# A change to a kernel

A Trainium2 kernel in Tile for eight cores. Each change is traced through the code before it is run; then its result is given, and at the end why.

## The inputs

From the reference program:

~~~python
kernel_name = 'mk_prb_d1_jaxref_r4_21e582'
~~~

The reference program's inputs, by name, type and shape, before any split over the cores:

~~~text
L0_attn_x: bfloat16 [4, 1024, 256]
L0_attn_Wq: bfloat16 [256, 256]
L0_attn_bq: bfloat16 [256]
L0_attn_Wk: bfloat16 [256, 256]
L0_attn_bk: bfloat16 [256]
L0_attn_Wv: bfloat16 [256, 256]
L0_attn_bv: bfloat16 [256]
L0_attn_Wo: bfloat16 [256, 256]
L0_attn_bo: bfloat16 [256]
L0_ffn_Wr: bfloat16 [256, 8]
L0_ffn_W1: bfloat16 [8, 256, 1024]
L0_ffn_b1: bfloat16 [8, 1024]
L0_ffn_W2: bfloat16 [8, 1024, 256]
L0_ffn_b2: bfloat16 [8, 256]
~~~

## The kernel

This version passes the check below.

~~~python
from collections import deque
import numpy as np
import ml_dtypes
from contextlib import ExitStack
from concourse import mybir
import concourse.bass as bass
F32 = mybir.dt.float32
BF = mybir.dt.bfloat16
I32 = mybir.dt.int32
U32 = mybir.dt.uint32
ACT = mybir.ActivationFunctionType
ALU = mybir.AluOpType
AX = mybir.AxisListType
ET = mybir.EngineType
GROUPS = [list(range(8))]
ALL8 = ("core_a", "core_b", "hbm")
GELU_AT = 47
N_A = 56
BOUND = (70.0 * 16.0) ** 2
def input_shard_spec():
    return {
        "L0_ffn_W1": (ALL8, None, None),
        "L0_ffn_b1": (ALL8, None),
        "L0_ffn_W2": (ALL8, None, None),
        "L0_ffn_b2": (ALL8, None),
    }
def _constants():
    b = ml_dtypes.bfloat16
    p = np.arange(128)
    ident = np.eye(128)
    upper = (p[:, None] < p[None, :]).astype(np.float32)
    iota = np.broadcast_to(p[None, :], (128, 128))
    perm = np.zeros((2, 128, 128))
    for a in range(2):
        for j in range(4):
            for i in range(16):
                perm[a, (2 * j + a) * 16 + i, 32 * j + i] = 1.0
    m = np.arange(32)
    blk = (p[:, None] // 16 == m[None, :] // 4).astype(np.float32)
    col = np.broadcast_to(np.arange(32)[None, :], (128, 32))
    row = np.broadcast_to(p[:, None], (128, 32))
    cb = np.concatenate([ident, upper, iota, perm[0], perm[1], blk, col, row], axis=1)
    cf = np.zeros((128, 96), np.float32)
    par = (p % 32) // 16
    quad = p // 32
    for a in range(2):
        cf[:, a] = par == a
        cf[:, 2 + a] = (par != a) & (p % 16 < 2)
        for s in range(2):
            cf[:, 4 + 2 * a + s] = (par == a) & (quad % 2 == s)
        for s in range(4):
            cf[:, 8 + 4 * a + s] = (par == a) & (quad == s)
    for k in range(5):
        cf[:, 16 + 7 * k:23 + 7 * k] = np.arange(1, 8)[None, :] * 2.0 ** (12 - 3 * k)
    inv = 1.0 / 10000.0 ** (np.arange(0, 16, 2, dtype=np.float32) / np.float32(16))
    fr = np.arange(1024, dtype=np.float32)[:, None] * inv[None, :]
    fr = np.repeat(fr, 2, axis=1).T
    cos = np.cos(fr)
    sin = np.sin(fr)
    sin[0::2] *= -1.0
    rope = np.stack([cos, sin], axis=1)
    rope = np.concatenate([rope, rope[:, :, :512]], axis=2)
    rope = np.tile(rope, (8, 1, 1))
    return cb.astype(b), cf, rope.astype(b)
def kernel(tc, ins, outs):
    nc = tc.nc
    V, S, P, T, D = nc.vector, nc.scalar, nc.gpsimd, nc.tensor, nc.sync
    x_all = ins["L0_attn_x"][:, :, :].flatten_outer_dims()
    cb_np, cf_np, rope_np = _constants()
    cb_d = nc.inline_tensor(cb_np, name="k_cb")
    cf_d = nc.inline_tensor(cf_np, name="k_cf")
    rope_d = nc.inline_tensor(rope_np, name="k_rope")
    pid = D.partition_id()
    half = pid % 2
    NOSYNC = mybir.DependencyInfo(mybir.DependencyClass.NoSync, mybir.DependencyReason.DATA)
    with ExitStack() as es:
        sb = es.enter_context(tc.sbuf_pool(name="sb", bufs=1))
        wk = es.enter_context(tc.sbuf_pool(name="wk", bufs=3))
        nmp = es.enter_context(tc.sbuf_pool(name="nm", bufs=1))
        pp = es.enter_context(tc.sbuf_pool(name="pp", bufs=8))
        dr = es.enter_context(tc.tile_pool(name="dr", bufs=1, space=bass.MemoryType.DRAM))
        psS = es.enter_context(tc.psum_pool(name="psS", bufs=2))
        psA = es.enter_context(tc.psum_pool(name="psA", bufs=1))
        psM = es.enter_context(tc.psum_pool(name="psM", bufs=2))
        psC = es.enter_context(tc.psum_pool(name="psC", bufs=1))
        x8 = sb.tile([128, 8, 256], BF, name="x8")
        cb = sb.tile([128, 768], BF, name="cb")
        ident, upper, iota = cb[:, 0:128], cb[:, 128:256], cb[:, 256:384]
        perm = [cb[:, 384:512], cb[:, 512:640]]
        blk = cb[:, 640:672]
        wr = sb.tile([128, 2, 8], BF, name="wr")
        W = {nm: sb.tile([128, 2, 256], BF, name="w_" + nm) for nm in ("Wq", "Wk", "Wv")}
        WS = {nm: sb.tile([128, 2, 256], BF, name="ws_" + nm) for nm in ("Wq", "Wk")}
        brow = sb.tile([3, 256], BF, name="brow")
        brs = sb.tile([3, 256], BF, name="brs")
        rope = sb.tile([128, 2, 1024], BF, name="rope")
        cf = sb.tile([128, 96], F32, name="cf")
        bos = sb.tile([1, 2, 256], BF, name="bos")
        wo = sb.tile([128, 2, 256], BF, name="wo")
        w1 = sb.tile([128, 2, 1024], BF, name="w1")
        w2 = sb.tile([128, 8, 256], BF, name="w2")
        b1h = sb.tile([128, 8], BF, name="b1h")
        mhalf = sb.tile([128, 4], F32, name="mhalf")
        ones = sb.tile([128, 128], BF, name="ones")
        mv = sb.tile([128, 8, 2], F32, name="mv")
        rstd = sb.tile([128, 8], F32, name="rstd")
        nmr = sb.tile([128, 8], F32, name="nmr")
        xn = sb.tile([128, 8, 256], BF, name="xn")
        xnT = sb.tile([128, 2, 1024], BF, name="xnT")
        xT = sb.tile([128, 2, 512], BF, name="xT")
        warm = sb.tile([128, 2], F32, name="warm")
        bc = sb.tile([128, 2, 6], F32, name="bc")
        bvs = sb.tile([128, 2], BF, name="bvs")
        a2a_i = sb.tile([128, 8, 12], F32, name="a2a_i")
        a2a_o = sb.tile([128, 8, 12], F32, name="a2a_o")
        pay = sb.tile([128, 32, 7], BF, name="pay")
        one64 = sb.tile([128, 64], F32, name="one64")
        vv = sb.tile([128, 8, 16, 32], BF, name="vv")
        dense = dr.tile([4096, 256], BF, name="dense")
        z = sb.tile([128, 2048], BF, name="z")
        mxc = sb.tile([128, 2], F32, name="mxc")
        def wload(eng, tile, nm):
            eng.dma_start(out=tile[:], in_=ins[nm][:, :].rearrange("(c p) n -> p c n", p=128))
        def swap_pairs(copy, dst, src):
            a = src.rearrange("p (n two) -> p n two", two=2)
            o = dst.rearrange("p (n two) -> p n two", two=2)
            for i in range(2):
                copy(o[:, :, i], a[:, :, 1 - i])
        def flat(t):
            return t[:].rearrange("p c n -> p (c n)")
        def bn(t):
            st = wk.tile([128, 6], F32, name="st")
            V.bn_stats(st[:], x8[:, t, :])
            return st
        def aggr(t, st):
            V.bn_aggr(mv[:, t, :], st[:])
        def inv_std(hh):
            ve = wk.tile([128, 4], F32, name="ve")
            sl = slice(4 * hh, 4 * hh + 4)
            V.tensor_scalar(ve[:], mv[:, sl, 1], 1e-5, None, op0=ALU.add)
            P.tensor_tensor(rstd[:, sl], ve[:], mhalf[:], op=ALU.pow)
        def stats(hh):
            ts = range(4 * hh, 4 * hh + 4)
            prev = None
            for t in ts:
                st = bn(t)
                if prev is not None:
                    aggr(t - 1, prev)
                prev = st
            aggr(4 * hh + 3, prev)
            inv_std(hh)
        def neg_mean(hh, eng):
            sl = slice(4 * hh, 4 * hh + 4)
            if eng is V:
                V.scalar_tensor_tensor(nmr[:, sl], in0=mv[:, sl, 0], scalar=-1.0, in1=rstd[:, sl], op0=ALU.mult, op1=ALU.mult)
            else:
                P.tensor_tensor(nmr[:, sl], mv[:, sl, 0], rstd[:, sl], op=ALU.mult)
                P.tensor_scalar(nmr[:, sl], nmr[:, sl], -1.0, None, op0=ALU.mult)
        def xnorm(t, eng):
            eng.tensor_scalar(xn[:, t, :], x8[:, t, :], rstd[:, t:t + 1], nmr[:, t:t + 1], op0=ALU.mult, op1=ALU.add)
        def transposes(pool, tag, src, t0, copies):
            pt = pool.tile([128, 2, 512], BF, name=tag)
            for t in range(4):
                for c in range(2):
                    T.transpose(pt[:, c, 128 * t:128 * t + 128], src[:, t0 + t, 128 * c:128 * c + 128], ident)
            for c, copy in enumerate(copies):
                copy(c, pt)
        order = es.enter_context(ExitStack())
        order.enter_context(tc.manual_schedule(engines={ET.DVE, ET.Pool, ET.Activation, ET.SP}))
        if True:
            S.dma_start(out=cb[:, 0:736], in_=cb_d[:, :])
            D.dma_start(out=x8[:, 0:4, :], in_=x_all[bass.ds(pid * 512, 512), :].rearrange("(t p) d -> p t d", p=128))
            S.dma_start(out=wr[:], in_=ins["L0_ffn_Wr"][:, :].rearrange("(c p) e -> p c e", p=128))
            wload(S, W["Wq"], "L0_attn_Wq")
            wload(S, W["Wk"], "L0_attn_Wk")
            for i, nm in enumerate(("bq", "bk", "bv")):
                D.dma_start(out=brow[i:i + 1, :], in_=ins["L0_attn_" + nm][:].rearrange("(o n) -> o n", o=1))
            V.memset(warm[:], 0.0)
            P.memset(mhalf[:], -0.5)
            P.memset(ones[:], 1.0)
            P.memset(mxc[:], 0.0)
            P.memset(one64[:], 1.0)
            P.memset(z[:], 0.0)
            P.memset(vv[:, :, :, 16:32], 1.0)
            S.activation(warm[:, 0:1], warm[:, 1:2], ACT.Exp)
            D.dma_start(out=rope[:], in_=rope_d[:, :, bass.ds(half * 512, 1024)])
            D.dma_start(out=cf[:], in_=cf_d[:, :])
            D.dma_start(out=x8[:, 4:8, :], in_=x_all[bass.ds((pid // 2) * 1024 + (1 - half) * 512, 512), :].rearrange("(t p) d -> p t d", p=128))
            wload(D, W["Wv"], "L0_attn_Wv")
            D.dma_start(out=b1h[:], in_=ins["L0_ffn_b1"][0, :].rearrange("(p c) -> p c", p=128))
            D.dma_start(out=bos[:, 0, :], in_=ins["L0_attn_bo"][:].rearrange("(o n) -> o n", o=1))
            D.dma_start(out=bos[:, 1, :], in_=ins["L0_ffn_b2"][:, :])
            wload(D, wo, "L0_attn_Wo")
            D.dma_start(out=w1[:], in_=ins["L0_ffn_W1"][0, :, :].rearrange("(c p) n -> p c n", p=128))
            D.dma_start(out=w2[:], in_=ins["L0_ffn_W2"][0, :, :].rearrange("(p c) n -> p c n", p=128))
            swap_pairs(P.tensor_copy, brs[:], brow[:])
            transposes(psS, "s", x8, 0, [lambda c, pt: S.copy(xT[:], pt[:])])
            stats(0)
            swap_pairs(S.copy, flat(WS["Wq"]), flat(W["Wq"]))
            lg = psC.tile([128, 5, 8], F32, name="c")
            for t in range(4):
                for c in range(2):
                    T.matmul(lg[:, t, :], lhsT=xT[:, c, 128 * t:128 * t + 128], rhs=wr[:, c, :], start=(c == 0), stop=(c == 1))
            for c in range(2):
                T.matmul(lg[:, 4, :], lhsT=ones[:], rhs=wr[:, c, :], start=(c == 0), stop=(c == 1))
            bps = psM.tile([128, 2, 6], F32, name="m")
            for t in range(2):
                T.matmul(bps[:, t, 0:3], lhsT=brow[:, 128 * t:128 * t + 128], rhs=ident[0:3, 0:3], start=True, stop=True)
                T.matmul(bps[:, t, 3:6], lhsT=brs[:, 128 * t:128 * t + 128], rhs=ident[0:3, 0:3], start=True, stop=True)
            b48 = [128, 4, 8]
            b84 = [128, 8, 4]
            csum = wk.tile([128, 1, 8], F32, name="csum")
            lo = sb.tile([128, 4, 8], F32, name="lo")
            mx = wk.tile([128, 4], F32, name="mx")
            sm = wk.tile([128, 4], F32, name="sm")
            rc = wk.tile([128, 4], F32, name="rc")
            ex = sb.tile([128, 4, 8], F32, name="ex")
            V.tensor_copy(csum[:], lg[:, 4:5, :])
            V.tensor_tensor(lo[:], csum[:].to_broadcast(b48), mv[:, 0:4, 0:1].to_broadcast(b48), op=ALU.mult)
            V.tensor_tensor(lo[:], lg[:, 0:4, :], lo[:], op=ALU.subtract)
            neg_mean(0, V)
            V.tensor_tensor(lo[:], lo[:], rstd[:, 0:4].unsqueeze(2).to_broadcast(b48), op=ALU.mult)
            P.tensor_copy(a2a_i[:, :, 4:8], rstd[:, 0:4].unsqueeze(1).to_broadcast(b84))
            P.tensor_copy(a2a_i[:, :, 8:12], nmr[:, 0:4].unsqueeze(1).to_broadcast(b84))
            xnorm(0, V)
            V.tensor_reduce(mx[:], lo[:], axis=AX.X, op=ALU.max)
            xnorm(1, V)
            V.tensor_tensor(lo[:], lo[:], mx[:].unsqueeze(2).to_broadcast(b48), op=ALU.subtract)
            S.activation(ex[:], lo[:], ACT.Exp)
            xnorm(2, V)
            xnorm(3, V)
            V.tensor_reduce(sm[:], ex[:], axis=AX.X, op=ALU.add)
            S.copy(bc[:], bps[:])
            swap_pairs(S.copy, flat(WS["Wk"]), flat(W["Wk"]))
            V.reciprocal(rc[:], sm[:])
            V.tensor_tensor(a2a_i[:, :, 0:4].rearrange("p e t -> p t e"), ex[:], rc[:].unsqueeze(2).to_broadcast(b48), op=ALU.mult)
            transposes(psS, "s", xn, 0, [lambda c, pt: S.copy(xnT[:, 0, 0:512], pt[:, 0, :]), lambda c, pt: V.tensor_copy(xnT[:, 1, 0:512], pt[:, 1, :])])
            with tc.collective(replica_groups=GROUPS, shared_outs=[a2a_o[:]], sems=1) as cc:
                (r,) = cc.sems
                inc = cc.remote_dma_broadcast_einops(a2a_o[:], a2a_i[:], remote_sem=r, rearrange="R p S f -> S p R f")
                cc.wait_inc(r, inc, acquire=[a2a_o[:]])
            stats(1)
            neg_mean(1, P)
            for t in range(4, 8):
                xnorm(t, P)
            for i in range(4):
                D.dma_start(out=dense[:].rearrange("(p q) d -> p (q d)", p=128)[:, i * 2048:(i + 1) * 2048], in_=z[:])
        def ns(g, qb):
            return 4 if g % 2 == 0 and qb == 0 else 2
        kg = [sb.tile([128, 1024], BF, name="kg%d" % g) for g in range(4)]
        qs = [sb.tile([128, ns(g, 0), 512], BF, name="qs%d" % g) for g in range(4)]
        qf = [sb.tile([128, 512], BF, name="qf%d" % t) for t in range(2)]
        kf = [sb.tile([128, 1024], BF, name="kf%d" % t) for t in range(2)]
        tt = {}
        def proj(nm, t, sl, pool, act=False):
            n = sl.stop - sl.start
            if pool is psS:
                pab = psS.tile([128, 2, 512], F32, name="s")
                pa, pb = pab[:, 0, 0:n], pab[:, 1, 0:n]
            elif n == 256:
                pab = psM.tile([128, 2, 256], F32, name="m")
                pa, pb = pab[:, 0, :], pab[:, 1, :]
            else:
                pa = psM.tile([128, 512], F32, name="m")[:]
                pb = psM.tile([128, 512], F32, name="m")[:]
            for wt, ps in ((W["W" + nm], pa), (WS["W" + nm], pb)):
                for c in range(2):
                    T.matmul(ps, lhsT=wt[:, c, 128 * t:128 * t + 128], rhs=xnT[:, c, sl], start=(c == 0), stop=(c == 1))
            t1 = wk.tile([128, 512], BF, name="t1")[:, 0:n]
            t2 = wk.tile([128, 512], BF, name="t2")[:, 0:n]
            i = "qkv".index(nm)
            tt[nm] = (t1, t2)
            for k, (ps, to) in enumerate(((pa, t1), (pb, t2))):
                bias = bc[:, t, 3 * k + i:3 * k + i + 1]
                if act:
                    S.activation(to, ps, ACT.Identity, bias=bias)
                    V.tensor_tensor(to, to, rope[:, k, sl], op=ALU.mult)
                else:
                    V.scalar_tensor_tensor(to, in0=ps, scalar=bias, in1=rope[:, k, sl], op0=ALU.add, op1=ALU.mult)
                yield
        def kproj(t, hh, pool, eng, act=False):
            sl = slice(512 * hh, 512 * hh + 512)
            yield from proj("k", t, sl, pool, act)
            t1, t2 = tt["k"]
            eng.tensor_tensor(kf[t][:, sl], t1, t2, op=ALU.add)
            for a in range(2):
                eng.tensor_scalar(kg[2 * t + a][:, sl], kf[t][:, sl], cf[:, a:a + 1], cf[:, 2 + a:3 + a], op0=ALU.mult, op1=ALU.add)
        def qproj(t, qb, pool, eng):
            sl = slice(256 * qb, 256 * qb + 256)
            yield from proj("q", t, sl, pool)
            t1, t2 = tt["q"]
            eng.tensor_tensor(qf[t][:, sl], t1, t2, op=ALU.add)
            for a in range(2):
                g = 2 * t + a
                for s in range(ns(g, qb)):
                    c = (8 + 4 * a + s) if ns(g, qb) == 4 else (4 + 2 * a + s)
                    if eng is V:
                        V.tensor_scalar(qs[g][:, s, sl], qf[t][:, sl], cf[:, c:c + 1], None, op0=ALU.mult)
                    else:
                        eng.tensor_scalar(qs[g][:, s, sl], qf[t][:, sl], cf[:, c:c + 1], cf[:, 95:96], op0=ALU.mult, op1=ALU.add)
        def vproj(k2):
            ps = psM.tile([128, 2, 256], F32, name="m")
            for i in range(2):
                for c in range(2):
                    T.matmul(ps[:, i, :], lhsT=xnT[:, c, 128 * (2 * k2 + i):128 * (2 * k2 + i) + 128], rhs=W["Wv"][:, c, :], start=(c == 0), stop=(c == 1))
            V.tensor_copy(vv[:, 2 * k2:2 * k2 + 2, :, 0:16], ps[:].rearrange("p k (h i) -> p k h i", h=16))
            yield
        queue = deque()
        def fill(n=1):
            while n > 0 and queue:
                if next(queue[0][1], queue) is queue:
                    queue.popleft()
                else:
                    n -= 1
        def ensure(*keys):
            while any(k == key for k, _ in queue for key in keys):
                fill()
        def run(g):
            for _ in g:
                pass
        oT = [[sb.tile([128, 2, 256], BF, name="oT%d%d" % (qb, t)) for t in range(2)] for qb in range(2)]
        shuf = [16 + i % 16 for i in range(32)]
        state = {"last": None, "acc": None, "n": 0}
        pend = deque()
        ALLU = [(0, 2 * t + a, kc) for t in range(2) for kc in range(8) for a in range(2)]
        ALLU += [(1, a, kc) for kc in range(8) for a in range(2)]
        ALLU += [(1, 2 + a, kc) for a in range(2) for kc in range(8)]
        def scores(qb, g, kc):
            ensure(("k", g // 2, kc // 4), ("q", g // 2, qb))
            s = psS.tile([128, 4, 256], F32, name="s")
            for b in range(2):
                lo_, hi_ = (0, 128) if ns(g, qb) == 4 else (64 * b, 64 * b + 64)
                sl = slice(2 * b, 2 * b + 2) if ns(g, qb) == 4 else slice(0, 2)
                T.matmul(s[:, 2 * b:2 * b + 2, :], lhsT=kg[g][lo_:hi_, 128 * kc:128 * kc + 128], rhs=qs[g][lo_:hi_, sl, 256 * qb:256 * qb + 256], start=True, stop=True)
            p = pp.tile([128, 4, 256], BF, name="p")
            state["last"] = S.activation(p[:], s[:], ACT.Exp, scale=0.0625)
            pend.append((qb, g, kc, p))
        def pv(redo=False):
            qb, g, kc, p = pend.popleft()
            ensure(("v", kc // 2))
            t, a = g // 2, g % 2
            if a == 0 and kc == 0 and not redo:
                state["acc"] = psA.tile([128, 2, 256], F32, name="acc")
            acc = state["acc"]
            for j in range(4):
                i = T.matmul(acc[32 * j:32 * j + 32, a, :], lhsT=vv[:, kc, 8 * t + 2 * j + a, :], rhs=p[:, j, :], start=(a == 0 and kc == 0), stop=(kc == 7), skip_group_check=True)
                if kc == 0 and a == 0:
                    state[j] = i
                if kc == 0 and a == 1:
                    tc.add_manual_dep(i.ins, state[j].ins.name, NOSYNC, reason="the bank's first write clears its flags")
            if kc == 7 and (qb, t) == (1, 1):
                ensure(*[k for k, _ in queue if k[0] == "n"])
                run(normalise(qb, t, acc, a, a + 1))
            elif kc == 7 and a == 1:
                g = normalise(qb, t, acc, 0, 2)
                if redo:
                    run(g)
                else:
                    ensure(*[k for k, _ in queue if k[0] == "n"])
                    next(g)
                    queue.append((("n", qb, t), g))
        def normalise(qb, t, acc, a0, a1):
            n = 256 * (a1 - a0)
            accs = nmp.tile([128, 512], F32, name="accs")
            rs = nmp.tile([128, 512], F32, name="rs")
            r32 = nmp.tile([128, 512], F32, name="r32")
            src = acc[:, a0:a1, :].rearrange("p a n -> p (a n)")
            if n == 512:
                V.tensor_copy(accs[:, 0:n], src)
                src = accs[:, 0:n]
                yield
            V.stream_shuffle(rs[:, 0:n], src, mask=shuf)
            yield
            for c in range(0, n, 128):
                V.reciprocal(r32[:, c:c + 128], rs[:, c:c + 128])
                yield
            V.tensor_tensor(oT[qb][t][:, a0:a1, :].rearrange("p a n -> p (a n)"), src, r32[:, 0:n], op=ALU.mult)
            yield
        def att(n=1, redo=False):
            for _ in range(n):
                if state["n"] == len(ALLU):
                    return
                scores(*ALLU[state["n"]])
                state["n"] += 1
                if len(pend) >= 4:
                    pv(redo)
                    pv(redo)
        def flush(redo=False):
            while pend:
                pv(redo)
        run(kproj(0, 0, psS, V, act=True))
        run(qproj(0, 0, psS, V))
        att(1)
        transposes(psM, "m", xn, 4, [lambda c, pt: S.copy(xnT[:, :, 512:1024], pt[:])])
        att(1)
        todo = (("v", 0), ("k", 0, 1), ("v", 1), ("q", 1, 0), ("v", 2), ("k", 1, 0), ("v", 3), ("k", 1, 1), ("q", 0, 1), ("q", 1, 1))
        for key in todo:
            if key[0] == "v":
                queue.append((key, vproj(key[1])))
            else:
                queue.append((key, (kproj if key[0] == "k" else qproj)(key[1], key[2], psM, P)))
        sc = sb.tile([128, 8, 4], F32, name="sc")
        V.tensor_copy(sc[:], a2a_o[:, :, 0:4])
        scv = sc[:].rearrange("p r t -> p (r t)")
        hi_i = sb.tile([128, 32], I32, name="hi_i")
        lo_i = sb.tile([128, 32], I32, name="lo_i")
        V.tensor_single_scalar(hi_i[:], scv.bitcast(I32), 15, op=ALU.logical_shift_right)
        V.tensor_single_scalar(lo_i[:], scv.bitcast(I32), 32760, op=ALU.bitwise_and)
        key1 = sb.tile([128, 32], F32, name="key1")
        V.tensor_copy(key1[:], hi_i[:])
        key2 = sb.tile([128, 32], F32, name="key2")
        V.tensor_copy(key2[:], lo_i[:])
        b732 = [128, 7, 32]
        def search(key, name, passes):
            thr = sb.tile([128, 1], F32, name=name)
            V.memset(thr[:], 0.0)
            for k in range(passes):
                st = cf[:, 16 + 7 * k:23 + 7 * k]
                ge = wk.tile(b732, BF, name="ge")
                V.scalar_tensor_tensor(ge[:], in0=key[:].unsqueeze(1).to_broadcast(b732), scalar=thr[:], in1=st.unsqueeze(2).to_broadcast(b732), op0=ALU.subtract, op1=ALU.is_ge)
                cnt = wk.tile([128, 7], BF, name="cnt")
                with nc.allow_low_precision("counts up to 32 are exact in bf16"):
                    V.tensor_reduce(cnt[:], ge[:], axis=AX.X, op=ALU.add)
                tot = psC.tile([128, 7], F32, name="c")
                T.matmul(tot[:], lhsT=ones[:], rhs=cnt[:], start=True, stop=True)
                fill()
                att(1)
                junk = wk.tile([128, 7], F32, name="junk")
                n = wk.tile([128, 1], F32, name="n")
                V.tensor_scalar(junk[:], tot[:], 1023.5, None, op0=ALU.is_ge, op1=ALU.add, accum_out=n[:])
                V.scalar_tensor_tensor(thr[:], in0=n[:], scalar=float(2 ** (12 - 3 * k)), in1=thr[:], op0=ALU.mult, op1=ALU.add)
                att(1)
            return thr
        pay3 = pay[:].rearrange("p (r t) k -> p r t k", r=8)
        P.tensor_copy(pay[:, :, 0], cb[:, 704:736])
        P.tensor_copy(pay[:, :, 1], cb[:, 672:704])
        P.tensor_copy(pay3[:, :, :, 2], a2a_o[:, :, 0:4])
        for k in range(2):
            src = a2a_o[:, :, 4 + 4 * k:8 + 4 * k]
            P.tensor_copy(pay3[:, :, :, 3 + 2 * k], src)
            P.tensor_tensor(pay3[:, :, :, 4 + 2 * k], src, pay3[:, :, :, 3 + 2 * k], op=ALU.subtract)
        h_t = search(key1, "h_t", 5)
        dlt = sb.tile([128, 32], F32, name="dlt")
        V.tensor_scalar(dlt[:], key1[:], h_t[:], 1.0, op0=ALU.subtract, op1=ALU.min)
        V.tensor_scalar(dlt[:], dlt[:], -1.0, 32768.0, op0=ALU.max, op1=ALU.mult)
        V.tensor_tensor(key2[:], key2[:], dlt[:], op=ALU.add)
        l_t = search(key2, "l_t", 4)
        ind = sb.tile([128, 2, 32], BF, name="ind")
        V.tensor_scalar(ind[:, 0, :], key2[:], l_t[:], None, op0=ALU.is_gt)
        V.tensor_scalar(ind[:, 1, :], key2[:], l_t[:], None, op0=ALU.is_equal)
        indf = ind[:].rearrange("p a c -> p (a c)")
        pf = psC.tile([128, 2, 64], F32, name="c")
        T.matmul(pf[:, 0, :], lhsT=upper, rhs=indf, start=True, stop=True)
        T.matmul(pf[:, 1, :], lhsT=ones[:], rhs=indf, start=True, stop=True)
        cs = sb.tile([128, 64], F32, name="cs")
        fill()
        att(2)
        V.tensor_tensor_scan(cs[:], one64[:], pf[:, 1, :], initial=0.0, op0=ALU.mult, op1=ALU.add)
        V.tensor_tensor(cs[:], cs[:], pf[:, 1, :], op=ALU.subtract)
        V.tensor_tensor(cs[:], cs[:], pf[:, 0, :], op=ALU.add)
        V.scalar_tensor_tensor(cs[:], in0=cs[:], scalar=-4096.0, in1=indf, op0=ALU.add, op1=ALU.mult)
        posi = sb.tile([128, 32], I32, name="posi")
        V.scalar_tensor_tensor(posi[:], in0=cs[:, 0:32], scalar=4096.0, in1=cs[:, 32:64], op0=ALU.add, op1=ALU.add)
        pl_i = sb.tile([128, 2, 32], I32, name="pl_i")
        V.tensor_single_scalar(pl_i[:, 0, :], posi[:], 127, op=ALU.bitwise_and)
        V.tensor_single_scalar(pl_i[:, 1, :], posi[:], 7, op=ALU.logical_shift_right)
        fill()
        att(1)
        plf = sb.tile([128, 2, 32], BF, name="plf")
        V.tensor_copy(plf[:], pl_i[:])
        ohh = sb.tile([128, 32, 8], BF, name="ohh")
        V.tensor_tensor(ohh[:], plf[:, 1, :].unsqueeze(2).to_broadcast([128, 32, 8]), iota[:, 0:8].unsqueeze(1).to_broadcast([128, 32, 8]), op=ALU.is_equal)
        rhs = sb.tile([128, 32, 7, 8], BF, name="rhs")
        idp = psC.tile([128, 56], F32, name="c")
        for q in range(4):
            cs8 = slice(8 * q, 8 * q + 8)
            b88 = [128, 8, 7, 8]
            V.tensor_tensor(rhs[:, cs8], pay[:, cs8].unsqueeze(3).to_broadcast(b88), ohh[:, cs8].unsqueeze(2).to_broadcast(b88), op=ALU.mult)
            oh = wk.tile([128, 8, 128], BF, name="oh")
            b8 = [128, 8, 128]
            V.tensor_tensor(oh[:], plf[:, 0, cs8].unsqueeze(2).to_broadcast(b8), iota.unsqueeze(1).to_broadcast(b8), op=ALU.is_equal)
            att(2)
            for i in range(8):
                c = 8 * q + i
                T.matmul(idp[:], lhsT=oh[:, i, :], rhs=rhs[:, c, :, :].rearrange("p k h -> p (k h)"), start=(c == 0), stop=(c == 31))
        ids = sb.tile([128, 7, 8], F32, name="ids")
        V.tensor_copy(ids[:], idp[:].rearrange("p (k h) -> p k h", k=7))
        tok = sb.tile([128, 8], U32, name="tok")
        V.scalar_tensor_tensor(tok[:], in0=ids[:, 1, :], scalar=128.0, in1=ids[:, 0, :], op0=ALU.mult, op1=ALU.add)
        gat = ids[:, 2, :]
        rn = sb.tile([128, 2, 8], F32, name="rn")
        V.tensor_tensor(rn[:], ids[:, 3:7:2, :], ids[:, 4:7:2, :], op=ALU.add)
        xs = [sb.tile([128, 256], BF, name="xs%d" % s) for s in range(8)]
        XT = sb.tile([128, 2, 1024], BF, name="XT")
        for s in range(8):
            P.indirect_dma_start(out=xs[s][:], out_offset=None, in_=x_all, in_offset=bass.IndirectOffsetOnAxis(ap=tok[:, s:s + 1], axis=0))
        P.tensor_copy(bvs[:], bc[:, :, 2])
        b1s = sb.tile([128, 8], F32, name="b1s")
        V.tensor_copy(b1s[:], b1h[:])
        hT = sb.tile([128, 8, 1024], BF, name="hT")
        rsb = sb.tile([128, 8, 4, 256], BF, name="rsb")
        def prep_a(s):
            xg = wk.tile([128, 256], BF, name="xg")
            V.tensor_scalar(xg[:], xs[s][:], rn[:, 0, s:s + 1], rn[:, 1, s:s + 1], op0=ALU.mult, op1=ALU.add)
            pt = psM.tile([128, 2, 128], BF, name="m")
            for c in range(2):
                T.transpose(pt[:, c, :], xg[:, 128 * c:128 * c + 128], ident)
            return pt
        def prep_b(s, pt):
            V.tensor_copy(XT[:, :, 128 * s:128 * s + 128], pt[:])
        resid = sb.tile([128, 4, 256], F32, name="resid")
        cvec = sb.tile([128, 256], F32, name="cvec")
        wog = sb.tile([128, 4, 256], BF, name="wog")
        def residual():
            cps = psM.tile([128, 256], F32, name="m")
            for c in range(2):
                T.matmul(cps[:], lhsT=bvs[:, c:c + 1].to_broadcast([128, 128]), rhs=wo[:, c, :], start=(c == 0), stop=False)
            T.matmul(cps[:], lhsT=ones[0:1, :], rhs=bos[:, 0, :], start=False, stop=True)
            V.tensor_copy(cvec[:], cps[:])
            for t in range(4):
                P.tensor_tensor(resid[:, t, :], cvec[:], x8[:, t, :], op=ALU.add)
            for t in range(2):
                ps = psM.tile([128, 2, 256], F32, name="m")
                for a in range(2):
                    T.matmul(ps[:, a, :], lhsT=perm[a], rhs=wo[:, t, :], start=True, stop=True)
                V.tensor_copy(wog[:, 2 * t:2 * t + 2, :], ps[:])
        def ffn_up():
            prev = state["last"]
            for c in range(8):
                u = psS.tile([128, 1024], F32, name="s")
                for h in range(2):
                    for k in range(2):
                        T.matmul(u[:, 512 * h:512 * h + 512], lhsT=w1[:, k, c:1024:8], rhs=XT[:, k, 512 * h:512 * h + 512], start=(k == 0), stop=(k == 1))
                i = S.activation(hT[:, c, :], u[:], ACT.Gelu, bias=b1s[:, c:c + 1])
                tc.add_manual_dep(i.ins, prev.ins.name, NOSYNC, reason="table order")
                prev = i
            return prev
        scat = []
        def down(s):
            y = psM.tile([128, 256], F32, name="m")
            for c in range(8):
                T.matmul(y[:], lhsT=hT[:, c, 128 * s:128 * s + 128], rhs=w2[:, c, :], start=(c == 0), stop=False)
            T.matmul(y[:], lhsT=ones[0:1, :], rhs=bos[:, 1, :], start=False, stop=True)
            ys = sb.tile([128, 256], BF, name="ys%d" % s)
            V.tensor_scalar(ys[:], y[:], gat[:, s:s + 1], None, op0=ALU.mult)
            i = P.indirect_dma_start(out=dense[:], out_offset=bass.IndirectOffsetOnAxis(ap=tok[:, s:s + 1], axis=0), in_=ys[:], in_offset=None)
            for q in scat:
                tc.declare_no_dep(i.ins, q.ins, reason="slots hold distinct tokens")
            scat.append(i)
        def combine():
            with tc.collective(replica_groups=GROUPS, shared_outs=[rsb[:]], shared_ins=[dense[:]], sems=1) as cc:
                (r,) = cc.sems
                inc = cc.remote_dma_broadcast_einops(rsb[:], dense[:], remote_sem=r, rearrange="R (S t p) n -> S p R t n", sizes=dict(t=4, p=128))
                cc.wait_inc(r, inc, acquire=[rsb[:]])
        fps = {}
        def out_pre(qb):
            ps = psM.tile([128, 2, 256], F32, name="m")
            fps[qb] = ps
            for i in range(2):
                for r in range(8):
                    T.matmul(ps[:, i, :], lhsT=ident, rhs=rsb[:, r, 2 * qb + i, :], start=(i == 0 and r == 0), stop=False, skip_group_check=True)
        of = outs[0][:, :, :].flatten_outer_dims().rearrange("(r t p) d -> p r t d", r=8, t=4, p=128)
        def out_post(qb):
            ps = fps[qb]
            for t in range(2):
                for a in range(2):
                    for i in range(2):
                        T.matmul(ps[:, i, :], lhsT=oT[qb][t][:, a, 128 * i:128 * i + 128], rhs=wog[:, 2 * t + a, :], start=False, stop=(t == 1 and a == 1), skip_group_check=True)
            fin = sb.tile([128, 2, 256], BF, name="fin%d" % qb)
            V.tensor_tensor(fin[:], ps[:], resid[:, 2 * qb:2 * qb + 2, :], op=ALU.add)
            every = sb.tile([128, 8, 512], BF, name="every%d" % qb)
            with tc.collective(replica_groups=GROUPS, shared_outs=[every[:]], sems=1) as cc:
                (r,) = cc.sems
                inc = cc.remote_dma_broadcast_einops(every[:], fin[:].rearrange("p t d -> p (t d)"), remote_sem=r, repeat="R p f -> S p R f")
                cc.wait_inc(r, inc, acquire=[every[:]])
            for r in range(8):
                (D if r % 2 else S).dma_start(out=of[:, r, 2 * qb:2 * qb + 2], in_=every[:, r, :].rearrange("p (t d) -> p t d", t=2))
        fill(3)
        att(2)
        pts = deque()
        for s in range(8):
            pts.append((s, prep_a(s)))
            att(1)
            if len(pts) > 1:
                prep_b(*pts.popleft())
        while pts:
            prep_b(*pts.popleft())
        nk = psM.tile([128, 512], F32, name="m")
        nq = psM.tile([64, 512], F32, name="m")
        for t in range(2):
            for hh in range(2):
                sq = wk.tile([128, 512], BF, name="sq")
                P.tensor_tensor(sq[:], kf[t][:, 512 * hh:512 * hh + 512], kf[t][:, 512 * hh:512 * hh + 512], op=ALU.mult)
                o = 64 * t + 32 * hh
                T.matmul(nk[o:o + 32, :], lhsT=blk, rhs=sq[:], start=True, stop=True)
            sq = wk.tile([128, 512], BF, name="sq")
            P.tensor_tensor(sq[:], qf[t][:], qf[t][:], op=ALU.mult)
            T.matmul(nq[32 * t:32 * t + 32, :], lhsT=blk, rhs=sq[:], start=True, stop=True)
        while state["n"] < GELU_AT:
            att(1)
            fill(1)
        state["glast"] = ffn_up()
        while queue:
            fill()
        V.tensor_reduce(mxc[:, 0:1], nk[:], axis=AX.X, op=ALU.max)
        V.tensor_reduce(mxc[0:64, 1:2], nq[:], axis=AX.X, op=ALU.max)
        mxb = sb.tile([128, 2], BF, name="mxb")
        V.tensor_scalar(mxb[:], mxc[:], 1e18, None, op0=ALU.min)
        mt = psM.tile([1, 2, 128], F32, name="m")
        for i in range(2):
            T.matmul(mt[:, i, :], lhsT=mxb[:, i:i + 1], rhs=ident, start=True, stop=True)
        m2 = sb.tile([1, 2], F32, name="m2")
        V.tensor_reduce(m2[:], mt[:], axis=AX.X, op=ALU.max)
        flag = sb.tile([1, 1], I32, name="flag")
        V.tensor_scalar(flag[:], m2[:, 0:1], m2[:, 1:2], BOUND, op0=ALU.mult, op1=ALU.is_gt)
        for s in range(8):
            att(1)
            if s == 0:
                tc.add_manual_dep(state["last"].ins, state["glast"].ins.name, NOSYNC, reason="table order")
            down(s)
            fill()
        residual()
        combine()
        while state["n"] < N_A:
            att(1)
            fill()
        flush()
        while queue:
            fill()
        fl = nc.values_load(flag[0:1, 0:1], engines=[ET.PE, ET.Activation, ET.DVE], min_val=0, max_val=1)
        order.close()
        with tc.If(fl > 0):
            for g in range(4):
                a = g % 2
                for qt in range(4):
                    m = ns(g, qt // 2)
                    mxr = wk.tile([128, 4], F32, name="mxr")
                    for j in range(4):
                        s = psS.tile([128, 1024], F32, name="s")
                        lo_, hi_ = (0, 128) if m == 4 else (64 * (j // 2), 64 * (j // 2) + 64)
                        for h in range(2):
                            T.matmul(s[:, 512 * h:512 * h + 512], lhsT=qs[g][lo_:hi_, j % m, 128 * qt:128 * qt + 128], rhs=kg[g][lo_:hi_, 512 * h:512 * h + 512], start=True, stop=True)
                        V.tensor_reduce(mxr[:, j:j + 1], s[:], axis=AX.X, op=ALU.max)
                    neg = wk.tile([128, 4, 2], BF, name="neg")
                    V.tensor_scalar(neg[:, :, 0], mxr[:], -1.0, None, op0=ALU.mult)
                    V.scalar_tensor_tensor(neg[:, :, 1], in0=mxr[:], scalar=-1.0, in1=neg[:, :, 0], op0=ALU.mult, op1=ALU.subtract)
                    for s_ in range(m):
                        pad = wk.tile([128, 4, 32], BF, name="pad")
                        V.memset(pad[:], 0.0)
                        o = 16 * (1 - a)
                        V.tensor_copy(pad[:, s_::m, o:o + 2], neg[:, s_::m, :])
                        tr = psM.tile([128, 128], F32, name="m")
                        T.matmul(tr[:], lhsT=pad[:].rearrange("p j i -> p (j i)"), rhs=ident, start=True, stop=True)
                        sl = qs[g][:, s_, 128 * qt:128 * qt + 128]
                        V.tensor_tensor(sl, sl, tr[:], op=ALU.add)
            state["n"] = 0
            att(N_A, redo=True)
            flush(redo=True)
        while state["n"] < len(ALLU):
            att(1)
        out_pre(0)
        out_post(0)
        out_pre(1)
        flush()
        while queue:
            fill()
        out_post(1)
~~~

## The check

Each version is built for the chip and then run in the instruction-level simulator with its race detector on. The run must end, and the outputs must be finite and agree with the reference within bounds. A version can fail by a data race, a semaphore race, a deadlock, NaN or inf, wrong values, a read of memory that it has not written, or a refusal by the build. The simulator fills memory that was never written with NaN and refuses most reads of bytes that still belong to an earlier tile. Tile gives a tile its slot at its first write; tiles of one tag take their slots in the order in which the code first writes them, while other ready work may be reordered; a deadlock over slots is found when the kernel is built.

## Change 1, to the kernel above

~~~diff
--- before.py
+++ after.py
@@ -14,8 +14,7 @@
 ET = mybir.EngineType
 GROUPS = [list(range(8))]
 ALL8 = ("core_a", "core_b", "hbm")
-GELU_AT = 47
-N_A = 56
+N_A = 47
 BOUND = (70.0 * 16.0) ** 2
 def input_shard_spec():
     return {
@@ -492,9 +491,6 @@
         V.tensor_tensor(rn[:], ids[:, 3:7:2, :], ids[:, 4:7:2, :], op=ALU.add)
         xs = [sb.tile([128, 256], BF, name="xs%d" % s) for s in range(8)]
         XT = sb.tile([128, 2, 1024], BF, name="XT")
-        for s in range(8):
-            P.indirect_dma_start(out=xs[s][:], out_offset=None, in_=x_all, in_offset=bass.IndirectOffsetOnAxis(ap=tok[:, s:s + 1], axis=0))
-        P.tensor_copy(bvs[:], bc[:, :, 2])
         b1s = sb.tile([128, 8], F32, name="b1s")
         V.tensor_copy(b1s[:], b1h[:])
         hT = sb.tile([128, 8, 1024], BF, name="hT")
@@ -552,39 +548,21 @@
                 (r,) = cc.sems
                 inc = cc.remote_dma_broadcast_einops(rsb[:], dense[:], remote_sem=r, rearrange="R (S t p) n -> S p R t n", sizes=dict(t=4, p=128))
                 cc.wait_inc(r, inc, acquire=[rsb[:]])
-        fps = {}
-        def out_pre(qb):
-            ps = psM.tile([128, 2, 256], F32, name="m")
-            fps[qb] = ps
-            for i in range(2):
-                for r in range(8):
-                    T.matmul(ps[:, i, :], lhsT=ident, rhs=rsb[:, r, 2 * qb + i, :], start=(i == 0 and r == 0), stop=False, skip_group_check=True)
         of = outs[0][:, :, :].flatten_outer_dims().rearrange("(r t p) d -> p r t d", r=8, t=4, p=128)
-        def out_post(qb):
-            ps = fps[qb]
-            for t in range(2):
-                for a in range(2):
-                    for i in range(2):
-                        T.matmul(ps[:, i, :], lhsT=oT[qb][t][:, a, 128 * i:128 * i + 128], rhs=wog[:, 2 * t + a, :], start=False, stop=(t == 1 and a == 1), skip_group_check=True)
-            fin = sb.tile([128, 2, 256], BF, name="fin%d" % qb)
-            V.tensor_tensor(fin[:], ps[:], resid[:, 2 * qb:2 * qb + 2, :], op=ALU.add)
-            every = sb.tile([128, 8, 512], BF, name="every%d" % qb)
-            with tc.collective(replica_groups=GROUPS, shared_outs=[every[:]], sems=1) as cc:
+        fin = [sb.tile([128, 2, 256], BF, name="fin%d" % qb) for qb in range(2)]
+        every = [sb.tile([128, 8, 512], BF, name="every%d" % qb) for qb in range(2)]
+        def project(ps, qb, t, start, stop):
+            for a in range(2):
+                for i in range(2):
+                    T.matmul(ps[:, i, :], lhsT=oT[qb][t][:, a, 128 * i:128 * i + 128], rhs=wog[:, 2 * t + a, :], start=(start and a == 0 and i == 0), stop=(stop and a == 1), skip_group_check=True)
+        def send(qb):
+            with tc.collective(replica_groups=GROUPS, shared_outs=[every[qb][:]], sems=1) as cc:
                 (r,) = cc.sems
-                inc = cc.remote_dma_broadcast_einops(every[:], fin[:].rearrange("p t d -> p (t d)"), remote_sem=r, repeat="R p f -> S p R f")
-                cc.wait_inc(r, inc, acquire=[every[:]])
+                inc = cc.remote_dma_broadcast_einops(every[qb][:], fin[qb][:].rearrange("p t d -> p (t d)"), remote_sem=r, repeat="R p f -> S p R f")
+                cc.wait_inc(r, inc, acquire=[every[qb][:]])
             for r in range(8):
-                (D if r % 2 else S).dma_start(out=of[:, r, 2 * qb:2 * qb + 2], in_=every[:, r, :].rearrange("p (t d) -> p t d", t=2))
-        fill(3)
-        att(2)
-        pts = deque()
-        for s in range(8):
-            pts.append((s, prep_a(s)))
-            att(1)
-            if len(pts) > 1:
-                prep_b(*pts.popleft())
-        while pts:
-            prep_b(*pts.popleft())
+                (D if r % 2 else S).dma_start(out=of[:, r, 2 * qb:2 * qb + 2], in_=every[qb][:, r, :].rearrange("p (t d) -> p t d", t=2))
+        P.tensor_copy(bvs[:], bc[:, :, 2])
         nk = psM.tile([128, 512], F32, name="m")
         nq = psM.tile([64, 512], F32, name="m")
         for t in range(2):
@@ -596,12 +574,9 @@
             sq = wk.tile([128, 512], BF, name="sq")
             P.tensor_tensor(sq[:], qf[t][:], qf[t][:], op=ALU.mult)
             T.matmul(nq[32 * t:32 * t + 32, :], lhsT=blk, rhs=sq[:], start=True, stop=True)
-        while state["n"] < GELU_AT:
-            att(1)
-            fill(1)
-        state["glast"] = ffn_up()
-        while queue:
-            fill()
+        for s in range(8):
+            P.indirect_dma_start(out=xs[s][:], out_offset=None, in_=x_all, in_offset=bass.IndirectOffsetOnAxis(ap=tok[:, s:s + 1], axis=0))
+        fill(2)
         V.tensor_reduce(mxc[:, 0:1], nk[:], axis=AX.X, op=ALU.max)
         V.tensor_reduce(mxc[0:64, 1:2], nq[:], axis=AX.X, op=ALU.max)
         mxb = sb.tile([128, 2], BF, name="mxb")
@@ -613,17 +588,18 @@
         V.tensor_reduce(m2[:], mt[:], axis=AX.X, op=ALU.max)
         flag = sb.tile([1, 1], I32, name="flag")
         V.tensor_scalar(flag[:], m2[:, 0:1], m2[:, 1:2], BOUND, op0=ALU.mult, op1=ALU.is_gt)
+        fill(2)
+        att(2)
+        pts = deque()
         for s in range(8):
+            pts.append((s, prep_a(s)))
             att(1)
-            if s == 0:
-                tc.add_manual_dep(state["last"].ins, state["glast"].ins.name, NOSYNC, reason="table order")
-            down(s)
-            fill()
-        residual()
-        combine()
+            if len(pts) > 1:
+                prep_b(*pts.popleft())
+        while pts:
+            prep_b(*pts.popleft())
         while state["n"] < N_A:
             att(1)
-            fill()
         flush()
         while queue:
             fill()
@@ -656,12 +632,39 @@
             state["n"] = 0
             att(N_A, redo=True)
             flush(redo=True)
-        while state["n"] < len(ALLU):
-            att(1)
-        out_pre(0)
-        out_post(0)
-        out_pre(1)
-        flush()
-        while queue:
-            fill()
-        out_post(1)
+        with tc.manual_schedule(engines={ET.DVE, ET.Pool, ET.Activation, ET.SP}):
+            glast = ffn_up()
+            residual()
+            for s in range(8):
+                att(1)
+                if s == 0:
+                    tc.add_manual_dep(state["last"].ins, glast.ins.name, NOSYNC, reason="table order")
+                down(s)
+                fill()
+            combine()
+            while queue:
+                fill()
+            ps0 = psM.tile([128, 2, 256], F32, name="m")
+            project(ps0, 0, 0, True, False)
+            project(ps0, 0, 1, False, True)
+            V.tensor_tensor(resid[:, 0:2, :], ps0[:], resid[:, 0:2, :], op=ALU.add)
+            while state["n"] < len(ALLU):
+                att(1)
+                fill()
+            ra = sb.tile([128, 4, 2, 256], BF, name="ra")
+            V.tensor_tensor(ra[:], rsb[:, 0:4, 0:2, :], rsb[:, 4:8, 0:2, :], op=ALU.add)
+            V.tensor_tensor(ra[:, 0:2], ra[:, 0:2], ra[:, 2:4], op=ALU.add)
+            V.tensor_tensor(ra[:, 0], ra[:, 0], ra[:, 1], op=ALU.add)
+            V.tensor_tensor(fin[0][:], ra[:, 0], resid[:, 0:2, :], op=ALU.add)
+            send(0)
+            flush()
+            while queue:
+                fill()
+            ps1 = psM.tile([128, 2, 256], F32, name="m")
+            project(ps1, 1, 0, True, False)
+            for i in range(2):
+                for r in range(8):
+                    T.matmul(ps1[:, i, :], lhsT=ident, rhs=rsb[:, r, 2 + i, :], start=False, stop=False, skip_group_check=True)
+            project(ps1, 1, 1, False, True)
+            V.tensor_tensor(fin[1][:], ps1[:], resid[:, 2:4, :], op=ALU.add)
+            send(1)
~~~

### Trace

**Step 1. The hunks in order.**
- Constants: `GELU_AT` goes, and `N_A` changes from 56 to 47.
- Gather block: the eight `indirect_dma_start` into `xs[s]` and the `bvs` copy leave their place after `rn`.
- Output helpers: `out_pre`/`out_post` become `project`/`send`. `fin` and `every` become lists.
- Before `nk`: `fill(3)`, `att(2)` and the prep loop are removed. The `bvs` copy is placed there.
- After the `nq` matmuls: the GELU loop, `ffn_up()` and the queue drain are removed. The gathers and `fill(2)` come in.
- After `flag`: `fill(2)`, `att(2)` and the prep loop come in. `down`, `residual` and `combine` leave.
- After the `If`: a second `manual_schedule` holds `ffn_up`, `residual`, `down`, `combine`, the tail units, `ps0`, `ps1`, `ra` and two sends.

**Step 2. Does the unit count still fit `N_A = 47`?**
Units traced before the old `fill(3)`:
- 2 at the start;
- 5×2 and 4×2 in the two searches, giving 20;
- `att(2)` gives 22, and `att(1)` gives 23;
- four `att(2)` give 31.

The new `att(2)` and eight `att(1)` reach 41, and `while state["n"] < N_A` reaches 47. Index 46 is (1,0,7). Inside the `If`, `state["n"] = 0; att(N_A, redo=True)` returns to 47, so both paths leave the same Python state. The accumulator for (1, t=0) stays open across the block. The redo path restarts it with `start=(a == 0 and kc == 0)`, and index 47, (1,1,7), finishes it. The counts agree.

**Step 3. What does the queue hold when `nk` is built?**
The removed `fill(3)` advanced `queue`. The moved block now reads `kf[t]` and `qf[t][:]` without it. Who writes those bytes before the read?

The queue order is v0, k01, v1, q10, v2, k10, v3, k11, q01, q11. A `vproj` yields once. A `kproj` or `qproj` yields twice, both inside `proj`. The lines after `yield from`, such as `eng.tensor_tensor(qf[t][:, sl], t1, t2, op=ALU.add)`, are traced only on a third `next`. In `fill`, exhaustion pops the item without decrementing `n`, so the same call goes on to the next item.

- Pass 1: `fill` takes v0's yield. Units 2 and 3 make `pend` 4 long. `pv` of unit 0 calls `ensure(("v", 0))`, which pops v0 and takes k01's first yield.
- Pass 2: k01's second yield.
- Pass 3: k01's tail, then v1's yield. Unit 4's `pv` (kc 2) pops v1 and takes q10's first.
- Pass 4: q10's second.
- Pass 5: q10's tail, then v2's yield. Unit 8's `pv` pops v2 and takes k10's first.
- Pass 6: k10's second.
- Pass 7: k10's tail, then v3's yield. Unit 12's `pv` pops v3 and takes k11's first.
- Pass 8: k11's second. Unit 15's `pv` appends `("n", 0, 0)` behind q11.
- Pass 9: k11's tail, then q01's first.
- The `fill()` before `att(2)`: q01's second.
- The `fill()` before `att(1)`: q01's tail, then q11's first.

As a sum, eleven `fill()` calls plus four extra yields from the `("v", …)` ensures make 15 yields. The todo list holds 4×1 + 6×2 = 16.

**Step 4. Can an `ensure` in units 23 to 30 finish q11?**
These units are g = 2 and 3 with qb = 0, at kc 3 to 7. Their scores ask for `("k", 1, …)` and `("q", 1, 0)`, which are both gone. Their `pv` calls reach unit 27 and ask only for v keys, also gone. Only qb = 1 with g // 2 = 1, unit 48, asks for `("q", 1, 1)`. The four-trip loop has no `fill`. So at `nk = psM.tile(...)` the queue is q11, stopped after its first yield, followed by n00.

**Step 5. The read.**
In the `nk` block the last trip, t = 1, executes `P.tensor_tensor(sq[:], qf[t][:], qf[t][:], op=ALU.mult)` over all 512 columns. `qf[1][:, 0:256]` was written by q10's tail. `qf[1][:, 256:512]` is written only by q11's tail, where `sl = slice(256, 512)`. That tail is now traced in the `fill(2)` after the gathers. No other line writes `qf`, and `qf1` has its own name in `sb`, so no memset or earlier tile covers those columns.

Tracking follows program order, and Pool is under `manual_schedule`, so the multiply comes before the add. On every schedule the multiply reads 128×256 bf16 elements that nothing has written. `kf` is complete, since k11's tail ran in pass 9.

In the passing code `fill(3)` gave q11's second yield, its tail and two n00 steps before the same read. That call is what covered the bytes.

**Step 6. Would a slot deadlock stop the build before that?**
In `psM`, q11's `pab` holds one slot, `nk` takes the other and `nq` needs `pab`'s. `pab` is freed by q11's second `scalar_tensor_tensor`, traced in `fill(2)` on DVE ahead of the `nk` reduce. That instruction needs only q11's matmuls, `rope`, and a `t2` buffer allocated at q11's first step. Nothing ahead of it on DVE waits for `nq`. The sixth `sq` waits at most for the third one's matmul into `nq`, which waits for that same DVE instruction. There is no cycle. `mt` then follows `nk`, and the first `pt` follows `nq`.

**Step 7. The remaining places.**
- Prep loop: at most two `pt` are live in two slots, and the gathers come before it on Pool.
- `ffn_up` takes `prev = state["last"]`, which may be an instruction inside the `If`. The passing code already linked unit 56 to a `state[j]` set in there. What the builder does with such an edge is not printed.
- `ps0` and `ps1` each have one `start=True`, on the first matmul of their bank. The Trainium skill's PSUM page says this clears the bank's bits, so later columns overwrite first and then add.
- `resid[:, 0:2, :]` plus `ps0` has one PSUM input on VectorE, which is legal. The `ra` adds are SBUF bf16 and read `rsb` after `combine()` acquires it.
- `fin[0]` and `fin[1]` are each written before their `send`.

None of these comes earlier than step 5.

**Step 8. Weighing.**
The certain fault is the Pool read of `qf[1][:, 256:512]` before its only writer. The simulator holds NaN there. The NaN would run on into `nq`, but the cause, met first, is a read of unwritten memory. The forecast is that the build completes and the simulated run fails at that multiply. NaN as the reported form is the nearest alternative.

Verdict before the run: it reads memory that it has not written, or goes out of bounds (chance of passing: 5 in 100).

### Result

The version read memory that it had not written, or went out of bounds.

~~~text
concourse.bass_interp.WorkerFailure: Worker process crashed during simulation: 1 (exit code 1), 2 (exit code 1), 3 (exit code 1), 4 (exit code 1), 5 (exit code 1), 6 (exit code 1), 7 (exit code 1), 8 (exit code 1)
Worker 1 raised RuntimeError: Attempt to read data for sbuf tensor qf1_307 (id: 66) accessed memory that's partially uninitialized
(The other workers' errors are in this exception's `raised`, and on stderr.)
~~~

## Trying a fix

Steps 3 to 5 found this fault: the partially uninitialized `qf1_307` is `qf[1]`, whose columns 256:512 the last `sq` multiply reads before the tail of `("q", 1, 1)` is traced. Removing `fill(3)` exposed it. The repair must trace that tail first; an `ensure` on its key does so.

~~~diff
--- before.py
+++ after.py
@@ -564,4 +564,5 @@
                 (D if r % 2 else S).dma_start(out=of[:, r, 2 * qb:2 * qb + 2], in_=every[qb][:, r, :].rearrange("p (t d) -> p t d", t=2))
         P.tensor_copy(bvs[:], bc[:, :, 2])
+        ensure(("q", 1, 1))
         nk = psM.tile([128, 512], F32, name="m")
         nq = psM.tile([64, 512], F32, name="m")
~~~

The `ensure` takes two fills: the second yield of q11, then its tail and one step of n00. Both `psM` slots can then pass to `nk` and `nq`, as in the passing order. The later `fill(2)` calls only advance n00, and the queue is drained before the `If`. What may still show is a fault behind this one in the new tail: the order edge into the `If`, or the bf16 sums in `ra`. Neither looks wrong, so passing is likely. Chance of passing: 79 in 100.

The patched version passed the check.

The run confirms the traced order: the build completes, no race is reported and the outputs agree in the simulator; the patched version was not run on a chip. It does not test the new tail alone, nor does a passing check prove each moved hunk. The `ensure` cures the fault and gives up no part of the change; only the start of `nk` again follows q11's tail in the code. No other place needs mending. "Removing `fill(3)` exposed it" is only half of the cause: `att(2)` and the prep loop also left from in front of `nk`. In the passing code the first trip of that loop traces unit 33, whose `att` calls `pv` for unit 31; that `pv` ensures `("n", 0, 0)`, which stands behind q11, so q11's tail would have been traced before `nk` even without `fill(3)`.

## Why change 1 failed

A generator's tail is emitted only when the generator is driven, so a started item may not yet have written its result. That rule comes from the code; the check adds the refusal of unwritten bytes. Before the change, `fill(3)` traced the tail before the read, and the `ensure` reached in the first trip of the prep loop would have done so without it. The change took both from in front of `nk`.

A chip could be harmed as well (not run): stale bytes would enter `nq`, `mxc` and `flag`, which chooses whether the block that shifts `qs` by row maxima runs.

The trace in hindsight. The forecast was right, and for the real cause. Steps 3 to 5 decided it; recounted, the 15 of 16 yields, units 23 to 30 in the loop over `q`, and unit 48 as the first to ask for `("q", 1, 1)` all hold.

Step 6 is false in the phrase "a `t2` buffer allocated at q11's first step". Tile gives a slot at the first write, which for `t2` is the second `scalar_tensor_tensor`; the finding of no cycle is unaffected. The same sentence leaves out the bias in `bc`, which was written long before. Step 3 calls the `nk` block moved; in the diff it stays, and `fill(3)` and the prep loop leave from in front of it. Step 2 speaks of the Python state on "both paths" and step 7 says that `state["last"]` "may be" inside the `If`: the body of the `If` is always traced, so there is one Python state, and that instruction is inside. Step 5 says of `fill(3)` "That call is what covered the bytes": it was the first call to do so, but the sentence misses the `ensure` in unit 31's `pv`, which stood before `nk` as well and left with the prep loop.

The failing run got past the build, so step 6's deadlock doubt is settled. Step 7 left open the edge from `state["last"]` into the `If`; the patched version keeps those lines and passes, so the builder accepts them.

To carry over. When a block moves across calls that drive a generator queue (`fill`, or an `ensure` reached inside `att`), or such calls leave from in front of it, count the yields up to its place and check that the tail writing each operand has been emitted, not just that its item was started.
